# # Attention residual of the second batch: accumulating DMA only on odd pairs, their normalization deferred by one trip, and the `x1` and `xp` buffers reassigned

A Trainium2 kernel in Tile, reviewed for correctness before it was run.

## The reference

~~~python
import numpy as np
import jax
import jax.numpy as jnp
def _softmax(x, axis=-1):
    return jax.nn.softmax(x, axis=axis)
def _gelu(x):
    return jax.nn.gelu(x, approximate=True)
def _silu(x):
    return jax.nn.silu(x)
def _sigmoid(x):
    return jax.nn.sigmoid(x)
def _layernorm(x, axis=-1, eps=1e-5):
    m = jnp.mean(x, axis=axis, keepdims=True)
    v = jnp.var(x, axis=axis, keepdims=True)
    return (x - m) / jnp.sqrt(v + eps)
def _scatter_add(tgt, idx, src, axis=0):
    return tgt.at[idx].add(src)
def _segment_sum(src, seg, n):
    return jax.ops.segment_sum(src, seg, n)
kernel_name = 'mk_conv_seq_d2_conv_nhwc64_d47880'
def setup_inputs(seed: int = 0):
    np.random.seed(seed)
    _w = jnp.asarray
    def _rec_inputs():
        import jax
        import jax.numpy as jnp
        _gk = jax.random.key(seed)
        x = -0.0003929 + 0.9999 * jax.random.normal(jax.random.fold_in(_gk, 1), (4, 512, 128, 64), jnp.float32)
        return x
    x = _rec_inputs()
    def _L0_conv_setup():
        import jax, jax.numpy as jnp
        import numpy as np
        from jax import lax
        F_DIM, H_DIM, D_STATE, KS = (128, 64, 64, 3)
        D = F_DIM * H_DIM
        FFN_MULT = 4
        B, T = (4, 512)
        def layernorm(x, g, b, eps=1e-05):
            m = jnp.mean(x, axis=-1, keepdims=True)
            v = jnp.mean((x - m) ** 2, axis=-1, keepdims=True)
            return (x - m) * lax.rsqrt(v + eps) * g + b
        def _forward(x, ln_attn_g, ln_attn_b, Wk, Wv, Wr, Wo, w_decay, ln_freq_g, ln_freq_b, freq_W, freq_b, ln_time_g, ln_time_b, time_W, time_b, time_ln_g, time_ln_b, ffn_W1, ffn_b1, ffn_W2, ffn_b2):
            b, t, f, h = x.shape
            d = f * h
            xn = layernorm(x.reshape(b, t, d), ln_attn_g, ln_attn_b)
            k = xn @ Wk
            v = xn @ Wv
            r = jax.nn.sigmoid(xn @ Wr)
            decay = jnp.exp(-jnp.exp(w_decay))
            kv = jnp.swapaxes(k * v, 0, 1)
            def step(s, kv_t):
                s = decay * s + kv_t
                return (s, s)
            _, states = lax.scan(step, jnp.zeros((b, D_STATE), x.dtype), kv)
            states = jnp.swapaxes(states, 0, 1)
            attn = r * states @ Wo
            x = x + attn.reshape(b, t, f, h)
            xn = layernorm(x.reshape(b, t, d), ln_freq_g, ln_freq_b).reshape(b, t, f, h)
            xc = jnp.swapaxes(xn, 2, 3).reshape(b * t, h, f)
            fo = lax.conv_general_dilated(xc, freq_W, (1,), 'SAME', dimension_numbers=('NCH', 'OIH', 'NCH'))
            fo = jax.nn.gelu(fo + freq_b[None, :, None])
            fo = jnp.swapaxes(fo.reshape(b, t, h, f), 2, 3)
            x = x + fo
            xn = layernorm(x.reshape(b, t, d), ln_time_g, ln_time_b)
            xt = jnp.swapaxes(xn, 1, 2)
            to = lax.conv_general_dilated(xt, time_W, (1,), [(KS - 1, 0)], dimension_numbers=('NCH', 'OIH', 'NCH'), feature_group_count=d)
            to = to + time_b[None, :, None]
            to = layernorm(jnp.swapaxes(to, 1, 2), time_ln_g, time_ln_b)
            x = x + to.reshape(b, t, f, h)
            mid = jax.nn.gelu(x @ ffn_W1 + ffn_b1)
            x = x + (mid @ ffn_W2 + ffn_b2)
            return x
        key = jax.random.key(seed)
        ks = jax.random.split(key, 12)
        sc = 0.02
        return {'x': jax.random.normal(ks[0], (B, T, F_DIM, H_DIM), jnp.float32), 'ln_attn_g': jnp.ones((D,), jnp.float32), 'ln_attn_b': jnp.zeros((D,), jnp.float32), 'ln_freq_g': jnp.ones((D,), jnp.float32), 'ln_freq_b': jnp.zeros((D,), jnp.float32), 'ln_time_g': jnp.ones((D,), jnp.float32), 'ln_time_b': jnp.zeros((D,), jnp.float32), 'Wk': jax.random.normal(ks[1], (D, D_STATE), jnp.float32) * sc, 'Wv': jax.random.normal(ks[2], (D, D_STATE), jnp.float32) * sc, 'Wr': jax.random.normal(ks[3], (D, D_STATE), jnp.float32) * sc, 'Wo': jax.random.normal(ks[4], (D_STATE, D), jnp.float32) * sc, 'w_decay': jax.random.normal(ks[5], (D_STATE,), jnp.float32) * 0.5, 'freq_W': jax.random.normal(ks[6], (H_DIM, H_DIM, KS), jnp.float32) * sc, 'freq_b': jnp.zeros((H_DIM,), jnp.float32), 'time_W': jax.random.normal(ks[7], (D, 1, KS), jnp.float32) * 0.1, 'time_b': jnp.zeros((D,), jnp.float32), 'time_ln_g': jnp.ones((D,), jnp.float32), 'time_ln_b': jnp.zeros((D,), jnp.float32), 'ffn_W1': jax.random.normal(ks[8], (H_DIM, H_DIM * FFN_MULT), jnp.float32) * sc, 'ffn_b1': jnp.zeros((H_DIM * FFN_MULT,), jnp.float32), 'ffn_W2': jax.random.normal(ks[9], (H_DIM * FFN_MULT, H_DIM), jnp.float32) * sc, 'ffn_b2': jnp.zeros((H_DIM,), jnp.float32)}
    _L0_conv_all = _L0_conv_setup()
    _L0_conv_in = {k: v for k, v in _L0_conv_all.items() if k in ('ln_attn_g', 'ln_attn_b', 'ln_freq_g', 'ln_freq_b', 'ln_time_g', 'ln_time_b', 'Wk', 'Wv', 'Wr', 'Wo', 'w_decay', 'freq_W', 'freq_b', 'time_W', 'time_b', 'time_ln_g', 'time_ln_b', 'ffn_W1', 'ffn_b1', 'ffn_W2', 'ffn_b2', )}
    del _L0_conv_all
    def _L1_conv_setup():
        import jax, jax.numpy as jnp
        import numpy as np
        KERNEL = 25
        NUM_MODES = 128
        def _moving_average(x, k):
            if k <= 1:
                return x
            left = k - 1 - (k - 1) // 2
            right = (k - 1) // 2
            xpad = jnp.concatenate([jnp.broadcast_to(x[:, :1], (x.shape[0], left) + x.shape[2:]), x, jnp.broadcast_to(x[:, -1:], (x.shape[0], right) + x.shape[2:])], axis=1)
            c = jnp.cumsum(xpad, axis=1)
            c = jnp.concatenate([jnp.zeros_like(c[:, :1]), c], axis=1)
            return (c[:, k:] - c[:, :-k]) / k
        key = jax.random.key(seed)
        k1, k2, k3 = jax.random.split(key, 3)
        B, T, N, C, M = (8, 512, 128, 64, NUM_MODES)
        x = jax.random.normal(k1, (B, T, N, C), dtype=jnp.float32)
        bound = float(np.sqrt(6.0 / (M + M)))
        w_real = jax.random.uniform(k2, (C, M, M), jnp.float32, -bound, bound)
        w_imag = jax.random.uniform(k3, (C, M, M), jnp.float32, -bound, bound)
        return {'x': x, 'w_real': w_real, 'w_imag': w_imag}
    _L1_conv_all = _L1_conv_setup()
    _L1_conv_in = {k: v for k, v in _L1_conv_all.items() if k in ('w_real', 'w_imag', )}
    del _L1_conv_all
    return {
        "x": x,
        "L0_conv_ln_attn_g": _L0_conv_in["ln_attn_g"],
        "L0_conv_ln_attn_b": _L0_conv_in["ln_attn_b"],
        "L0_conv_ln_freq_g": _L0_conv_in["ln_freq_g"],
        "L0_conv_ln_freq_b": _L0_conv_in["ln_freq_b"],
        "L0_conv_ln_time_g": _L0_conv_in["ln_time_g"],
        "L0_conv_ln_time_b": _L0_conv_in["ln_time_b"],
        "L0_conv_Wk": _L0_conv_in["Wk"],
        "L0_conv_Wv": _L0_conv_in["Wv"],
        "L0_conv_Wr": _L0_conv_in["Wr"],
        "L0_conv_Wo": _L0_conv_in["Wo"],
        "L0_conv_w_decay": _L0_conv_in["w_decay"],
        "L0_conv_freq_W": _L0_conv_in["freq_W"],
        "L0_conv_freq_b": _L0_conv_in["freq_b"],
        "L0_conv_time_W": _L0_conv_in["time_W"],
        "L0_conv_time_b": _L0_conv_in["time_b"],
        "L0_conv_time_ln_g": _L0_conv_in["time_ln_g"],
        "L0_conv_time_ln_b": _L0_conv_in["time_ln_b"],
        "L0_conv_ffn_W1": _L0_conv_in["ffn_W1"],
        "L0_conv_ffn_b1": _L0_conv_in["ffn_b1"],
        "L0_conv_ffn_W2": _L0_conv_in["ffn_W2"],
        "L0_conv_ffn_b2": _L0_conv_in["ffn_b2"],
        "L1_conv_w_real": _L1_conv_in["w_real"],
        "L1_conv_w_imag": _L1_conv_in["w_imag"],
    }
def reference(x, L0_conv_ln_attn_g, L0_conv_ln_attn_b, L0_conv_ln_freq_g, L0_conv_ln_freq_b, L0_conv_ln_time_g, L0_conv_ln_time_b, L0_conv_Wk, L0_conv_Wv, L0_conv_Wr, L0_conv_Wo, L0_conv_w_decay, L0_conv_freq_W, L0_conv_freq_b, L0_conv_time_W, L0_conv_time_b, L0_conv_time_ln_g, L0_conv_time_ln_b, L0_conv_ffn_W1, L0_conv_ffn_b1, L0_conv_ffn_W2, L0_conv_ffn_b2, L1_conv_w_real, L1_conv_w_imag):
    import jax
    import jax.numpy as jnp
    def _L0_conv_ref(x, ln_attn_g, ln_attn_b, ln_freq_g, ln_freq_b, ln_time_g, ln_time_b, Wk, Wv, Wr, Wo, w_decay, freq_W, freq_b, time_W, time_b, time_ln_g, time_ln_b, ffn_W1, ffn_b1, ffn_W2, ffn_b2):
        import jax, jax.numpy as jnp
        import numpy as np
        from jax import lax
        F_DIM, H_DIM, D_STATE, KS = (128, 64, 64, 3)
        D = F_DIM * H_DIM
        FFN_MULT = 4
        B, T = (4, 512)
        def layernorm(x, g, b, eps=1e-05):
            m = jnp.mean(x, axis=-1, keepdims=True)
            v = jnp.mean((x - m) ** 2, axis=-1, keepdims=True)
            return (x - m) * lax.rsqrt(v + eps) * g + b
        def _forward(x, ln_attn_g, ln_attn_b, Wk, Wv, Wr, Wo, w_decay, ln_freq_g, ln_freq_b, freq_W, freq_b, ln_time_g, ln_time_b, time_W, time_b, time_ln_g, time_ln_b, ffn_W1, ffn_b1, ffn_W2, ffn_b2):
            b, t, f, h = x.shape
            d = f * h
            xn = layernorm(x.reshape(b, t, d), ln_attn_g, ln_attn_b)
            k = xn @ Wk
            v = xn @ Wv
            r = jax.nn.sigmoid(xn @ Wr)
            decay = jnp.exp(-jnp.exp(w_decay))
            kv = jnp.swapaxes(k * v, 0, 1)
            def step(s, kv_t):
                s = decay * s + kv_t
                return (s, s)
            _, states = lax.scan(step, jnp.zeros((b, D_STATE), x.dtype), kv)
            states = jnp.swapaxes(states, 0, 1)
            attn = r * states @ Wo
            x = x + attn.reshape(b, t, f, h)
            xn = layernorm(x.reshape(b, t, d), ln_freq_g, ln_freq_b).reshape(b, t, f, h)
            xc = jnp.swapaxes(xn, 2, 3).reshape(b * t, h, f)
            fo = lax.conv_general_dilated(xc, freq_W, (1,), 'SAME', dimension_numbers=('NCH', 'OIH', 'NCH'))
            fo = jax.nn.gelu(fo + freq_b[None, :, None])
            fo = jnp.swapaxes(fo.reshape(b, t, h, f), 2, 3)
            x = x + fo
            xn = layernorm(x.reshape(b, t, d), ln_time_g, ln_time_b)
            xt = jnp.swapaxes(xn, 1, 2)
            to = lax.conv_general_dilated(xt, time_W, (1,), [(KS - 1, 0)], dimension_numbers=('NCH', 'OIH', 'NCH'), feature_group_count=d)
            to = to + time_b[None, :, None]
            to = layernorm(jnp.swapaxes(to, 1, 2), time_ln_g, time_ln_b)
            x = x + to.reshape(b, t, f, h)
            mid = jax.nn.gelu(x @ ffn_W1 + ffn_b1)
            x = x + (mid @ ffn_W2 + ffn_b2)
            return x
        return _forward(x, ln_attn_g, ln_attn_b, Wk, Wv, Wr, Wo, w_decay, ln_freq_g, ln_freq_b, freq_W, freq_b, ln_time_g, ln_time_b, time_W, time_b, time_ln_g, time_ln_b, ffn_W1, ffn_b1, ffn_W2, ffn_b2)
    def _L1_conv_ref(x, w_real, w_imag):
        import jax, jax.numpy as jnp
        import numpy as np
        KERNEL = 25
        NUM_MODES = 128
        def _moving_average(x, k):
            if k <= 1:
                return x
            left = k - 1 - (k - 1) // 2
            right = (k - 1) // 2
            xpad = jnp.concatenate([jnp.broadcast_to(x[:, :1], (x.shape[0], left) + x.shape[2:]), x, jnp.broadcast_to(x[:, -1:], (x.shape[0], right) + x.shape[2:])], axis=1)
            c = jnp.cumsum(xpad, axis=1)
            c = jnp.concatenate([jnp.zeros_like(c[:, :1]), c], axis=1)
            return (c[:, k:] - c[:, :-k]) / k
        B, T, N, C = x.shape
        M = w_real.shape[-1]
        trend = _moving_average(x, KERNEL)
        seasonal = x - trend
        xf = jnp.fft.rfft(seasonal, axis=1)
        xs = xf[:, :M]
        W = w_real + 1j * w_imag
        ys = jnp.einsum('bmnc,cmk->bknc', xs, W)
        F = T // 2 + 1
        yf = jnp.concatenate([ys, jnp.zeros((B, F - M, N, C), dtype=ys.dtype)], axis=1)
        filt = jnp.fft.irfft(yf, n=T, axis=1)
        return trend + filt
    def _gn(v, G=32, eps=1e-5):
        B_, H_, W_, C_ = v.shape
        g = v.reshape(B_, H_, W_, G, C_ // G)
        m = jnp.mean(g, axis=(1, 2, 4), keepdims=True)
        s = jnp.var(g, axis=(1, 2, 4), keepdims=True)
        return ((g - m) / jnp.sqrt(s + eps)).reshape(v.shape)
    def _ln_c(v, eps=1e-6):
        m = jnp.mean(v, axis=-1, keepdims=True)
        s = jnp.var(v, axis=-1, keepdims=True)
        return (v - m) / jnp.sqrt(s + eps)
    def _ln_t(v, eps=1e-5):
        m = jnp.mean(v, axis=-1, keepdims=True)
        s = jnp.var(v, axis=-1, keepdims=True)
        return (v - m) / jnp.sqrt(s + eps)
    def _to_tokens(v):
        B_, H_, W_, C_ = v.shape
        return v.reshape(B_, H_ * W_, C_)
    def _from_tokens(t, like):
        return t.reshape(like.shape)
    x = _L0_conv_ref(x, L0_conv_ln_attn_g, L0_conv_ln_attn_b, L0_conv_ln_freq_g, L0_conv_ln_freq_b, L0_conv_ln_time_g, L0_conv_ln_time_b, L0_conv_Wk, L0_conv_Wv, L0_conv_Wr, L0_conv_Wo, L0_conv_w_decay, L0_conv_freq_W, L0_conv_freq_b, L0_conv_time_W, L0_conv_time_b, L0_conv_time_ln_g, L0_conv_time_ln_b, L0_conv_ffn_W1, L0_conv_ffn_b1, L0_conv_ffn_W2, L0_conv_ffn_b2)
    x = _L1_conv_ref(x, L1_conv_w_real, L1_conv_w_imag)
    return x
~~~

## The kernel before

This version passed the check below.

Parts that the change does not touch are left out, as marked.

~~~python
from contextlib import ExitStack
import numpy as np
import concourse.bass as bass
import concourse.tile as tile
from concourse import mybir
from concourse.masks import make_identity
from concourse._compat import with_exitstack
F32 = mybir.dt.float32
AF = mybir.ActivationFunctionType
ALU = mybir.AluOpType
PSUM = bass.MemoryType.PSUM
DRAM = bass.MemoryType.DRAM
P = 128
T = 512
NF = 128
H = 64
D = NF * H
NCH = D // P
SL = 512
NS = D // SL
NPR = NCH // 2
NT = T // P
S = 64
FF = 4 * H
M = 128
KMA = 25
HALO = KMA // 2
TURN = 16
MODES = np.concatenate([np.arange(0, M, 4), np.arange(2, M, 4), np.arange(1, M, 2)])
IMAG = np.roll(MODES, H)
HALVES = np.arange(D).reshape(-1, 2, 2, 2, H)
HALVES[:, 1] = HALVES[:, 1, :, ::-1].copy()
HALVES = HALVES.reshape(D)
EPS = 1e-5
# ... lines 35 to 60 left out
):
    B = x.shape[0]
    dram = ctx.enter_context(tc.tile_pool(name="dram", bufs=1, space=DRAM))
    x4 = [dram.tile([T, D], F32, tag=f"x4_{b}", name=f"x4_{b}") for b in range(B)]
# ... lines 65 to 67 left out
def layer0(ctx, tc, dram, x, xt, vecs, wkvr, wo, wdec, wconv, fbias, w1, fb1, w2, fb2, x4):
    nc = tc.nc
    B = x.shape[0]
    x2d = [dram.tile([NCH, P, T], F32, tag=f"x2_{b}", name=f"x2_{b}") for b in range(B)]
    tod = [dram.tile([NCH, P, T], F32, tag=f"to_{b}", name=f"to_{b}") for b in range(B)]
    cgd = dram.tile([NCH, 2, P], F32, tag="cgd", name="cgd")
    decay = ctx.enter_context(tc.tile_pool(name="decay", bufs=1))
    fr = ctx.enter_context(tc.tile_pool(name="fr", bufs=3))
    const = ctx.enter_context(tc.tile_pool(name="const", bufs=1))
    bk = ctx.enter_context(tc.tile_pool(name="bk", bufs=2))
    rowp = ctx.enter_context(tc.tile_pool(name="rowp", bufs=1))
    tiny = ctx.enter_context(tc.tile_pool(name="tiny", bufs=2))
    ps_a = ctx.enter_context(tc.tile_pool(name="ps_a", bufs=1, space=PSUM))
    ps_c = ctx.enter_context(tc.tile_pool(name="ps_c", bufs=1, space=PSUM))
    ps_s = ctx.enter_context(tc.tile_pool(name="ps_s", bufs=1, space=PSUM))
    ps_m = ctx.enter_context(tc.tile_pool(name="ps_m", bufs=1, space=PSUM))
    ps_p = ctx.enter_context(tc.tile_pool(name="ps_p", bufs=1, space=PSUM))
    def two(pool, tag):
        return pool.tile([P, 2, SL], F32, tag=tag, name=tag)
    ident = const.tile([P, P], F32, name="ident")
    make_identity(nc, ident)
    mhalf = const.tile([P, NT], F32, name="mhalf")
    nc.gpsimd.memset(mhalf, -0.5)
    ones = const.tile([P, 32], F32, name="ones")
    nc.gpsimd.memset(ones, 1.0)
    pick = const.tile([P, 2], F32, name="pick")
# ... lines 94 to 96 left out
    onesd = const.tile([P, 1], F32, name="onesd")
    nc.gpsimd.memset(onesd, 1.0 / D)
    def load(name, src):
        t = const.tile(list(src.shape), F32, name=name)
# ... lines 101 to 110 left out
    sel = const.tile([P, 2, 2, S], F32, name="sel")
# ... lines 112 to 116 left out
    decb = decay.tile([P, T], F32, name="decb")
    nc.vector.tensor_copy(decb, dec.to_broadcast([P, T]))
    cgr = const.tile([P, NPR, H], F32, name="cgr")
    at_one = const.tile([P, 2], F32, name="at_one")
    nc.vector.tensor_reduce(at_one[:, 0:1], ident.rearrange("p (q k) -> p q k", k=32)[:, :, 1], mybir.AxisListType.X, ALU.add)
    nc.vector.tensor_scalar(at_one[:, 1:2], at_one[:, 0:1], -1.0, 1.0, ALU.mult, ALU.add)
    tb_all = vec[:, TB, :]
    fix = vec[:, G3 : B3 + 1, :].rearrange("p k c -> p c k")
    AHEAD = 14
# ... lines 126 to 130 left out
    def prepare():
        both = rowp.tile([P, SL], F32, tag="rg", name="both")[:, 0:P].rearrange("p (k c) -> p k c", k=2)
        pcs = two(ps_c, "c"), two(ps_m, "m")
        for k, v in ((0, G2), (1, B2)):
            for r in range(2):
# ... lines 136 to 143 left out
                for q in range(2):
                    j = r if q == 0 else 1 - r
                    for d, n in neighbours(q, 0):
# ... lines 147 to 150 left out
                        nc.tensor.matmul(
                            pcs[r][halves[n], k, first : last + 1 : 4], lhsT=wc_sb[rs, qn, P:],
                            rhs=vec[rs, v, first + d : last + d + 1 : 4], start=False, stop=True,
                            skip_group_check=True,
                        )
# ... lines 156 to 162 left out
        cgt = rowp.tile([P, SL], F32, tag="state", name="cgt")[:, 0:P]
# ... lines 164 to 171 left out
        t012 = rowp.tile([P, SL], F32, tag="rg", name="t012")[:, 0 : 3 * NCH].rearrange("p (k c) -> p k c", k=3)
        t0, t1, t2 = t012[:, 0, :], t012[:, 1, :], t012[:, 2, :]
        nc.vector.tensor_tensor(t0, vec[:, W0, :], vec[:, B3, :], ALU.mult)
        nc.vector.tensor_tensor(t1, vec[:, W1, :], vec[:, B3, :], ALU.mult)
        nc.vector.tensor_tensor(t1, t1, t0, ALU.add)
        nc.vector.tensor_tensor(t2, vec[:, W2, :], vec[:, B3, :], ALU.mult)
        nc.vector.tensor_tensor(t2, t2, t1, ALU.add)
        nc.vector.tensor_tensor(tb_all, vec[:, TB, :], t2, ALU.add)
        for k in (W0, W1, W2):
            nc.vector.tensor_tensor(vec[:, k, :], vec[:, k, :], vec[:, G3, :], ALU.mult)
        nc.vector.tensor_scalar_mul(fix[:, :, 0], t1, -1.0)
        nc.vector.tensor_scalar_mul(fix[:, :, 1], t0, -1.0)
# ... lines 184 to 187 left out
    def cols(name):
        return tiny.tile([P, NT], F32, tag=name, name=name)
# ... lines 190 to 203 left out
    def finish(st, bank, tag):
        s_sb = rowp.tile([P, SL], F32, tag="s", name="s_sb")
# ... lines 206 to 213 left out
        me = tiny.tile([P, NT, 2], F32, tag=f"me{tag}", name="me")
        nc.vector.tensor_copy(me.rearrange("p t k -> p (t k)"), pm[:, 0 : 2 * NT])
        return me[:, :, 0], me[:, :, 1]
    def moments(mean, square, tag):
        var, rs, mrs = cols(f"var{tag}"), cols(f"rs{tag}"), cols(f"mrs{tag}")
        nc.vector.tensor_tensor(var, mean, mean, ALU.mult)
        nc.vector.tensor_tensor(var, square, var, ALU.subtract)
        rsqrt(rs, var)
        nc.vector.tensor_tensor(mrs, mean, rs, ALU.mult)
        return rs, mrs
    def rows(bank, a, b, names):
        both = rowp.tile([P, 2, SL], F32, tag=names, name=names)
# ... lines 226 to 230 left out
        return both[:, 0, :], both[:, 1, :]
    def pair_of(row):
        return row.unsqueeze(1).to_broadcast([P, 2, SL])
    def load_x(b, i):
        xp = fr.tile([P, 2, SL], F32, tag="xp", name="xp")
        nc.sync.dma_start(xp, xt[b, 2 * i : 2 * i + 2].rearrange("c p t -> p c t"))
        return xp
    def spare(tag, n):
        return fr.tile([P, 2, n], F32, tag=tag, name=tag, bufs={"z": 4, "wx": 2}.get(tag, 3))
# ... lines 240 to 243 left out
    def of_p():
        return ps_p.tile([P, SL], F32, tag="p", name="p")
# ... lines 246 to 253 left out
    free_s = [True]
    feeding = [False]
    held = [False]
    narrowly = set()
    unscanned = [True]
    def project(b):
        pa = two(ps_m, "m") if b == 1 else two(ps_a, "a")
        held[0] = b == 1
        if b == 0:
            psum_w = ps_p.tile([P, SL], F32, tag="p", name="psum_w")
        stt = rowp.tile([P, NT, NS, 6], F32, tag="stt", name="stt")
# ... lines 265 to 270 left out
        def statistics(i, xk):
            s, h = i // 2, i % 2 * 2
            for t in range(2):
                stats = nc.vector.bn_stats(stt[:, h + t, s, :], xk[:, t, :])
                if b > 1:
                    tc.keep_in_program_order(stats)
        def weights(i):
            if i < NPR:
                w = spare("wx", 4 * S + SL).rearrange("p k n -> p (k n)")[:, 0 : 16 * S]
                w = w.rearrange("p (c s) -> p c s", c=4)
                nc.sync.dma_start(w, wkvr[2 * i : 2 * i + 4, :, 0 : 4 * S].rearrange("c p s -> p c s"))
                for k in range(2):
                    ws[i + k] = w[:, 2 * k : 2 * k + 2, :]
        def scale_weights(i, wq, pinned=False):
            for j in range(2):
                w = wq[:, j, 0 : 3 * S]
                scaled = nc.vector.tensor_scalar_mul(w, w, vec[:, G1, 2 * i + j : 2 * i + j + 1])
                if pinned:
                    tc.keep_in_program_order(scaled)
        ws, xps, xks = {}, {}, {}
        if b > 1:
            weights(0)
            scale_weights(0, ws[0])
            xps[0] = load_x(b, 0)
        for i in range(NPR):
            first, last = i == 0, i == NPR - 1
            if b > 1:
                xks[i] = token_major(i, two(bk, "sq" if i % 2 else "x2"))
                if i % 2 == 0:
                    weights(i + 2)
                if not last:
                    xps[i + 1] = load_x(b, i + 1)
                wq, xp = ws.pop(i), xps.pop(i)
                for k in (i - 2, NPR - 2, NPR - 1) if last else (i - 2,):
                    if k in xks:
                        statistics(k, xks.pop(k))
            else:
                if unscanned[0]:
                    wq, xk = two(fr, "x1")[:, :, 0 : 4 * S + 3], spare("z", SL)
                else:
                    both = spare("wx", 4 * S + SL)
                    wq, xk = both[:, :, 0 : 4 * S], both[:, :, 4 * S :]
                n = 4 * S + 2 * (b == 0)
                nc.sync.dma_start(wq[:, :, 0 : n], wkvr[2 * i : 2 * i + 2, :, 0 : n].rearrange("c p s -> p c s"))
                xp = load_x(b, i)
                statistics(i, token_major(i, xk))
            if b == 0:
# ... lines 318 to 325 left out
            if b < 2:
                scale_weights(i, wq)
            elif not last:
                scale_weights(i + 1, ws[i + 1], True)
            for j in range(2):
                for k in range(2):
                    nc.tensor.matmul(
                        pa[:, k, :], lhsT=wq[:, j, k * P : (k + 1) * P], rhs=xp[:, j, :],
                        start=first and j == 0, stop=last and j == 1,
                    )
                yield 1.0
        kvrg = rowp.tile([P, 2, SL], F32, tag="kvrg", name="kvrg")
        nc.scalar.copy(kvrg, pa)
        held[0] = False
        projected[b] = (kvrg, stt, psum_w) if b == 0 else (kvrg, stt)
    def scan(b):
        kvrg, stt, *left = projected.pop(b)
        bank = of_p if b == 1 else of_a
        rs, sq = cols("rs1"), cols("sq1")
        mean = cols("mean1")
        var = cols("var1")
        mv = tiny.tile([P, NT, 2], F32, tag="mv", name="mv")
        for t in range(NT):
            nc.vector.bn_aggr(mv[:, t, :], stt[:, t, :, :])
        nc.vector.tensor_copy(mean, mv[:, :, 0])
        nc.vector.tensor_tensor(sq, mean, mean, ALU.mult)
        nc.vector.tensor_tensor(sq, sq, mv[:, :, 1], ALU.add)
        nc.vector.tensor_copy(var, mv[:, :, 1])
        rsqrt(rs, var)
        if b == 0:
            psum_w, = left
            w_sb = rowp.tile([P, SL], F32, tag="rg", name="w_sb")
            nc.vector.tensor_copy(w_sb[0 : S + 2, 0 : 4 * S + 3], psum_w[0 : S + 2, 0 : 4 * S + 3])
            twice = rowp.tile([P, SL], F32, tag="state", name="twice")
            t4 = twice[S : S + 2, 0 : 6 * S].rearrange("p (q i s) -> p q i s", i=2, s=S)
            for i in range(2):
                nc.vector.tensor_copy(t4[:, :, i, :], w_sb[S : S + 2, 0 : 3 * S].rearrange("p (q s) -> p q s", s=S))
            pw = bank()
            for q in range(3):
                nc.tensor.matmul(
                    pw[:, 2 * q : 2 * q + 2], lhsT=twice[S : S + 2, 2 * S * q : 2 * S * (q + 1)],
                    rhs=ident[S : S + 2, S : S + 2], start=True, stop=True,
                )
            pq = pw[:, P : P + S + 3]
            nc.tensor.matmul(
                pq, lhsT=sel[0:S, 0, :, :].rearrange("p i s -> p (i s)"), rhs=w_sb[0:S, 3 * S : 4 * S + 3],
                start=True, stop=True,
            )
            gw = sums["gw"] = const.tile([P, 3], F32, name="gw")
            bw = sums["bw"] = const.tile([P, 3], F32, name="bw")
            pw3 = pw[:, 0:6].rearrange("p (q k) -> p q k", k=2)
            nc.vector.tensor_scalar_mul(gw, pw3[:, :, 0], -1.0)
            nc.vector.tensor_copy(bw, pw3[:, :, 1])
            qo = sums["qo"] = const.tile([P, S + 1], F32, name="qo")
            nc.vector.tensor_copy(qo[S:P, 0:S], pq[S:P, 0:S])
            nc.vector.tensor_scalar_mul(qo[S:P, S:], pq[S:P, S + 2 :], 1.0 / D)
        gw, bw, qo = sums["gw"], sums["bw"], sums["qo"]
        rb, mb = yield from rows(bank, rs, mean, "rm" if b > 1 else "rm3")
        if b == 0:
            kv = two(fr, "x1")
        else:
            kv = spare("wx", 4 * S + SL)[:, :, 0:SL]
        for k in range(2):
            pk = bank()
            nc.tensor.matmul(
                pk, lhsT=sel[:, k, :, :].rearrange("p i s -> p (i s)"), rhs=kvrg[:, 0, :],
                start=True, stop=True,
            )
            nc.vector.scalar_tensor_tensor(kv[:, k, :], mb, gw[:, k : k + 1], pk, ALU.mult, ALU.add)
            nc.vector.tensor_tensor(kv[:, k, :], kv[:, k, :], rb, ALU.mult)
            yield CHAIN
        pr = bank()
        nc.tensor.matmul(
            pr, lhsT=sel[0:S, 0, :, :].rearrange("p i s -> p (i s)"), rhs=kvrg[0:S, 1, :],
            start=True, stop=True,
        )
        rg = rowp.tile([P, SL], F32, tag="rg", name="rg")
        nc.vector.scalar_tensor_tensor(rg, mb, gw[:, 2:3], pr, ALU.mult, ALU.add)
        nc.vector.tensor_tensor(rg, rg, rb, ALU.mult)
        nc.scalar.activation(rg, rg, AF.Sigmoid, bias=bw[:, 2:3])
        nc.vector.tensor_scalar(kv[:, 1, :], kv[:, 1, :], bw[:, 1:2], None, ALU.add)
        nc.vector.scalar_tensor_tensor(kv[:, 0, :], kv[:, 0, :], bw[:, 0:1], kv[:, 1, :], ALU.add, ALU.mult)
        state = rowp.tile([P, SL], F32, tag="state", name="state")
        nc.vector.tensor_tensor_scan(state, decb, kv[:, 0, :], 0.0, ALU.mult, ALU.add)
        rst = rowp.tile([P, SL], F32, tag="rst", name="rst", bufs=2)
        nc.vector.tensor_tensor(rst, rg, state, ALU.mult)
        yield CHAIN
        pq = bank()
        nc.tensor.matmul(pq[S:P, :], lhsT=qo[S:P, 0:S], rhs=rst[S:P, :], start=True, stop=True)
        hs = rowp.tile([P, SL], F32, tag="rg", name="hs")
        nc.vector.scalar_tensor_tensor(hs[S:P, :], kvrg[S:P, 1, :], 2.0, pq[S:P, :], ALU.mult, ALU.add)
        nc.vector.tensor_tensor(hs[S:P, :], hs[S:P, :], rst[S:P, :], ALU.mult)
        yield CHAIN
        pe = bank()
        for t in range(NT):
            tt = slice(t * P, (t + 1) * P)
            nc.tensor.matmul(pe[:, t : t + 1], lhsT=rst[S:P, tt], rhs=qo[S:P, S:], start=True, stop=True)
            nc.tensor.matmul(pe[:, NT + t : NT + t + 1], lhsT=hs[S:P, tt], rhs=onesd[S:P, :], start=True, stop=True)
        mean2 = cols("mean2")
        nc.vector.tensor_tensor(mean2, pe[:, 0:NT], mean, ALU.add)
        nc.vector.tensor_tensor(sq, pe[:, NT : 2 * NT], sq, ALU.add)
        rs, mrs = moments(mean2, sq, 2)
        scanned[b] = rst, rs, mrs
        unscanned[0] = False
        yield CHAIN
    def attend_and_convolve(b):
        rst, rs, mrs = scanned.pop(b)
        rb, mb = yield from rows(of_a, rs, mrs, "rm4" if b == 1 else "rm")
        nc.vector.tensor_scalar(mb, mb, at_one[:, 1:2], at_one[:, 0:1], ALU.mult, ALU.add)
        x1s, zs, ws, waiting = {}, {}, {}, {}
        by_dma = b == 1
        late = 3 if by_dma else 2
        def attend(i):
            if not by_dma:
                xp = load_x(b, i)
            wo_sb = fr.tile([P, P], F32, tag="wo", name="wo_sb")
            nc.sync.dma_start(wo_sb, wo[:, i, :])
            at = two(ps_a, "a")
            for j in range(2):
                js = slice(j * S, (j + 1) * S)
                nc.tensor.matmul(at[:, j, :], lhsT=wo_sb[js, :], rhs=rst[js, :], start=True, stop=True)
            x1 = x1s[i] = spare("xp" if by_dma and i % 2 else "x1", SL)
            if by_dma:
                nc.scalar.copy(x1, at)
                nc.gpsimd.dma_start(x1, xt[b, 2 * i : 2 * i + 2].rearrange("c p t -> p c t"), accum_op=ALU.add)
            else:
                nc.vector.tensor_tensor(x1, at, xp, ALU.add)
            z = fr.tile([P, 2, SL], F32, tag="z", name="z", bufs=4)
            for j in range(2):
                zs[2 * i + j] = z[:, j, :]
            nc.vector.tensor_tensor(z, x1, pair_of(rb), ALU.mult)
        def scaled(i):
            wcs = fr.tile([P, 2, P + H], F32, tag="wcs", name="wcs")
            for j in range(2):
                c = 2 * i + j
                ws[c] = wcs[:, j, :]
                nc.scalar.mul(wcs[:, j, :], wc_sb[:, i % 2, :], vec[:, G2, c : c + 1])
        def convolve(i):
            cv = c_bank() if i % 2 or held[0] else two(ps_m, "m")
            for h in range(2):
                for j in range(2):
                    q = 32 * (2 * h + j)
                    nc.tensor.matmul(
                        cv[h * H : (h + 1) * H, j, :], lhsT=cgr[q : q + 2, i, :], rhs=mb[q : q + 2, :],
                        start=True, stop=False,
                    )
            for j in range(2):
                c = 2 * i + j
                for n, h in neighbours(i % 2, c):
                    if 0 <= n < NCH:
                        rs = halves[rows_of(n // 2 % 2, n - c)]
                        nc.tensor.matmul(
                            cv[halves[h], j, :], lhsT=ws[n][rs, P:], rhs=zs[n][rs, :], start=False, stop=False
                        )
            for j in range(2):
                c = 2 * i + j
                nc.tensor.matmul(cv[:, j, :], lhsT=ws[c][:, 0:P], rhs=zs[c], start=False, stop=True)
            nc.scalar.activation(cv, cv, AF.Gelu_apprx_tanh)
            x2 = two(bk, "x2")
            nc.vector.tensor_tensor(x2, cv, x1s.pop(i), ALU.add)
            nc.gpsimd.dma_start(x2d[b][2 * i : 2 * i + 2].rearrange("c p t -> p c t"), x2)
            sq2 = bk.tile([P, 2, SL], F32, tag="sq", name="sq2")
            nc.scalar.activation(sq2, x2, AF.Square)
            for c in (2 * i - 2, 2 * i - 1):
                zs.pop(c, None)
                ws.pop(c, None)
            if i + 2 < NPR:
                scaled(i + 2)
            waiting[i] = x2, sq2
        for i in range(NPR + late + 1):
            while begin[attend_and_convolve] < b + (min(i, 3) - 3) / 4:
                yield BLOCKED
            if i < 2:
                scaled(i)
            if i < NPR:
                attend(i)
                yield 1.0
            if late <= i < NPR + late:
                convolve(i - late)
                yield 5.0
            while i == 3 and feeding[0]:
                yield BLOCKED
            if i == 3:
                st = ps_s.tile([P, SL], F32, tag="s", name="st")
                free_s[0] = False
            if i > late:
                add_up(st, i - late - 1, *waiting.pop(i - late - 1), i == late + 1, i == NPR + late)
                yield 1.0
            if b == 0 and i >= NPR and i < NPR + 2:
                begin[attend_and_convolve] = b + (0.25 if i == NPR else 0.75)
        begin[attend_and_convolve], free_s[0] = b + 1, True
        mean3, sq3 = yield from finish(st, of_a, 3)
        carried[b] = moments(mean3, sq3, 3)
    def fetch(tag, src, b, i):
        t = bk.tile([P, 2, SL], F32, tag=tag, name=tag, bufs=3 if tag == "kx" else 2)
        nc.sync.dma_start(t, src[b][2 * i : 2 * i + 2].rearrange("c p t -> p c t"))
        return t
    def normed(b, i, x2, xr, rb, mb, pinned=False):
        nc.sync.dma_start(x2, x2d[b][2 * i : 2 * i + 2].rearrange("c p t -> p c t"))
        first = nc.vector.tensor_tensor(xr, x2, pair_of(rb), ALU.mult)
        if pinned:
            tc.keep_in_program_order(first)
        nc.vector.tensor_tensor(xr, xr, pair_of(mb), ALU.subtract)
    def tapped(b, i, xr, to, pinned=False):
        for j in range(2):
            c = slice(2 * i + j, 2 * i + j + 1)
            nc.scalar.activation(
                to[:, j, :], xr[:, j, :], AF.Identity, bias=tb_all[:, c], scale=vec[:, W2, c]
            )
            for k, w in ((1, W1), (2, W0)):
                tap = nc.vector.scalar_tensor_tensor(
                    to[:, j, k:], xr[:, j, : SL - k], vec[:, w, c], to[:, j, k:], ALU.mult, ALU.add
                )
                if pinned and j == 0 and k == 1:
                    tc.keep_in_program_order(tap)
        cc = slice(2 * i, 2 * i + 2)
        nc.gpsimd.tensor_tensor(to[:, :, 0:2], to[:, :, 0:2], fix[:, cc, :], ALU.add)
        nc.gpsimd.dma_start(tod[b][cc].rearrange("c p t -> p c t"), to)
    def convolve_ahead(b, bank):
        rb, mb = yield from rows(bank, *carried[b], "rm3")
        ahead[b] = rb, mb
        for i in range(AHEAD):
            xr = spare("x1", SL)
            normed(b, i, xr, xr, rb, mb, True)
            yield
            tapped(b, i, xr, spare("z", SL), True)
            yield
    def convolve_time(b):
        bank = of_a if b == B - 1 else of_p
        made = AHEAD if b in ahead else 0
        moment = carried.pop(b)
        if made:
            rb, mb = ahead.pop(b)
        else:
            rb, mb = yield from rows(bank, *moment, "rm" if b == B - 1 else "rm3")
        st = bank()
        waiting, added = [], 0
        n = NPR - made
        for k in range(n + 2):
            while waiting and waiting[0][0] == k - 2:
                add_up(st, 0, *waiting.pop(0)[1:], added == 0, added == NPR - 1)
                added += 1
            if k < n:
                if b == B - 1:
                    x2, xr, to, sq = spare("xp", SL), spare("x1", SL), spare("z", SL), two(bk, "sq")
                else:
                    x2 = bk.tile([P, 2, SL], F32, tag="kx", name="x2", bufs=3)
                    xr, to = two(bk, "kd"), bk.tile([P, 2, SL], F32, tag="k3", name="to", bufs=3)
                    sq = bk.tile([P, 2, SL], F32, tag="sq4", name="sq4", bufs=2)
                normed(b, made + k, x2, xr, rb, mb, made > 0 and k < 4)
                tapped(b, made + k, xr, to)
                nc.scalar.activation(sq, to, AF.Square)
                waiting.append((k, to, sq))
                i = k * made // n
                if i != (k + 1) * made // n:
                    to = fetch("kh", tod, b, i)
                    sq = bk.tile([P, 2, SL], F32, tag="mid", name="sq5", bufs=4)
                    nc.scalar.activation(sq, to, AF.Square)
                    waiting.append((k, to, sq))
            yield 7.0 * (NPR + 2) / (n + 2)
        mean, sq = yield from finish(st, bank, 4)
        causal[b] = moments(mean, sq, 4)
    def residual(b, i):
        rb, mb = scale[b]
        x2 = fetch("kx", x2d, b, i)
        to = fetch("kh", tod, b, i)
        d = two(bk, "kd")
        nc.vector.tensor_tensor(d, to, pair_of(rb), ALU.mult)
        nc.vector.tensor_tensor(d, d, pair_of(mb), ALU.subtract)
        return x2, d
    def add_residual(b, i, x2, d):
        x3 = spare("z", SL) if b == B - 1 and i < 2 else bk.tile([P, 2, SL], F32, tag="k3", name="x3", bufs=3)
        for j in range(2):
            c = slice(2 * i + j, 2 * i + j + 1)
            tc.keep_in_program_order(nc.scalar.activation(
                d[:, j, :], d[:, j, :], AF.Identity, bias=vec[:, B4, c], scale=vec[:, G4, c]
            ))
# ... lines 603 to 611 left out
    def feed_forward(b):
# ... lines 613 to 615 left out
        turn = [0]
        while not free_s[0]:
            yield BLOCKED
        feeding[0] = True
# ... lines 620 to 622 left out
        def widen(i, q):
# ... lines 624 to 631 left out
            mid = mids[i, q] = bk.tile([P, 2, SL], F32, tag="mid", name="mid", bufs=4)
            nc.scalar.activation(mid, pm, AF.Gelu_apprx_tanh, bias=fb1_sb[:, q : q + 1])
        def narrow(i, q):
            if q == 0:
                sums2[i] = of_p(), ps_s.tile([P, SL], F32, tag="s", name="pb")
# ... lines 637 to 646 left out
            if lag > 1:
                pair = spare("wx", 4 * S + SL)[:, :, 0:SL]
                x4s[i] = [pair[:, j, :] for j in range(2)]
            else:
                x4s[i] = [bk.tile([P, SL], F32, tag="x4t", name="x4t", bufs=3) for _ in range(2)]
            for j, pa in enumerate(sums2.pop(i)):
                nc.vector.scalar_tensor_tensor(x4s[i][j], pa, fb2_sb, x3[:, j, :], ALU.add, ALU.add)
        def store(i):
# ... lines 655 to 659 left out
            if i % 2 == 0:
                obs[s] = bk.tile([P, NT, SL], F32, tag="ob", name="ob")
# ... lines 662 to 672 left out
        done = 0.0
        quarter = 2.25 * (NPR + 1) / (NPR + lag)
        widen(0, 0)
        widen(0, 1)
        for i in range(NPR + lag):
            if i >= lag:
                store(i - lag)
            for q in range(4):
                done += quarter
                if i < NPR:
                    if q < 2:
                        widen(i, q + 2)
                    elif i + 1 < NPR:
                        widen(i + 1, q - 2)
                    if i + 2 < NPR and q == 1:
                        coming = residual(b, i + 2)
                    if i + 2 < NPR and q == 3:
                        x3s[i + 2] = add_residual(b, i + 2, *coming)
                    narrow(i, q)
                if q == 3 and b + 2 < B and i > 1:
                    early = early or convolve_ahead(b + 1, lambda: unit()[:, 0, :])
                    next(early, None)
                if q == 3 or narrowly:
                    yield done
                    done = 0.0
        feeding[0] = False
    CHAIN = 6.0
    BLOCKED = -1.0
    def run(b, stages):
        for stage, share in stages:
            for weight in stage(b):
                if weight == CHAIN or stage is attend_and_convolve:
                    narrowly.add((stage, b))
                elif weight != BLOCKED:
                    narrowly.discard((stage, b))
                yield BLOCKED if weight == BLOCKED else weight * share / whole[stage]
            narrowly.discard((stage, b))
    def in_turn(leads, *pairs):
        at, running = [0.0, 0.0], [None, None]
        def step(k):
            n = int(at[k])
            b, *stages = pairs[n][k]
            if running[k] is None:
                first = stages[0][0]
                if first in needed and b not in needed[first]:
                    return False
                running[k] = run(b, stages)
            share = next(running[k], None)
            if share == BLOCKED:
                return False
            if share is None:
                running[k] = None
# ... lines 725 to 728 left out
        while min(at) < len(pairs):
            n = int(at[0])
            lead = leads[n] + (leads[n + 1] - leads[n]) * (at[0] - n) if n < len(pairs) else 0.0
            k = 1 if at[1] < at[0] + lead else 0
            if at[k] >= len(pairs) or not step(k):
                step(1 - k)
    def nothing(b):
        yield 1.0
    J, Z, A, C, O, F = project, scan, attend_and_convolve, convolve_time, open_feed, feed_forward
    begin[A] = 0
    needed = {A: scanned, C: carried, O: causal, F: opened}
    whole = {
        J: 2.0 * NPR, Z: 7 * CHAIN, A: 7.0 * NPR + 3 * CHAIN, C: 7.0 * (NPR + 2) + 3 * CHAIN, O: 4 * CHAIN,
        F: 9.0 * (NPR + 1), nothing: 1.0,
    }
    with tc.manual_schedule(engines={nc.tensor.engine}):
# ... lines 745 to 759 left out
def layer1(ctx, tc, x4, wri, dftv, dftd, dfte, idfte, idfto, avg, avgh, out):
    nc = tc.nc
    B = len(x4)
    CG = 4
    G = 2
    dft = ctx.enter_context(tc.tile_pool(name="dft", bufs=1))
    io = ctx.enter_context(tc.tile_pool(name="io", bufs=2))
    const = ctx.enter_context(tc.tile_pool(name="const1", bufs=1))
    spec = ctx.enter_context(tc.tile_pool(name="spec", bufs=1))
    ps = ctx.enter_context(tc.tile_pool(name="ps", bufs=4, space=PSUM))
    def load(pool, eng, name, src):
        t = pool.tile(list(src.shape), F32, name=name)
# ... lines 772 to 780 left out
    def bank(tag):
        return ps.tile([P, SL], F32, tag=tag, name=tag)
# ... lines 783 to 791 left out
    def slab(b, s):
        xin = io.tile([P, NT, SL], F32, tag="big", name="xin", bufs=5)
# ... lines 794 to 797 left out
    def shifted_slab(b, s):
        xin = io.tile([P, NT, SL], F32, tag="big", name="xin", bufs=5)
# ... lines 800 to 804 left out
    def transform(b, xf):
        for g in range(NS // 2):
            edge = io.tile([P, SL], F32, tag="edge", name="edge")
            uv, ev, pf = [], [], []
            for k in range(2):
# ... lines 810 to 817 left out
                u = io.tile([P, 2, SL], F32, tag="uv0", name="u")
                v = io.tile([P, 2, SL], F32, tag="uv1", name="v")
                nc.vector.tensor_tensor(v, xin[:, 0:2, :], xin[:, 2:4, :], ALU.subtract)
                nc.vector.tensor_tensor(u, xin[:, 0:2, :], xin[:, 2:4, :], ALU.add)
                t = io.tile([P, 2, SL], F32, tag="ev", name="ev")
# ... lines 823 to 827 left out
            for k in range(2):
                for i in range(2):
                    for r in range(2):
                        h = 1 - r
                        nc.tensor.matmul(
                            pf[k][r][h * H : (h + 1) * H, :], lhsT=dftd_sb[:, i, r, :], rhs=uv[k][:, i, :],
                            start=(i == 0), stop=False,
                        )
            for k in range(2):
                for i in range(2):
                    for r in range(2):
                        q = r * H + i * H // 2
                        nc.tensor.matmul(
                            pf[k][r][q : q + H // 2, :], lhsT=dftv_sb[:, i, r, :], rhs=ev[k][:, i, :],
                            start=True, stop=False,
                        )
            for k in range(2):
                for r in range(2):
                    at = slice(k * H + 32 * r, k * H + 32 * r + 2 * TURN)
                    for h in range(2):
                        hs = slice(h * H, (h + 1) * H)
                        nc.tensor.matmul(
                            pf[k][r][hs, :], lhsT=dfte_sb[at, hs], rhs=edge[at, :] if k + r else first,
                            start=False, stop=True,
                        )
            for k in range(2):
# ... lines 854 to 856 left out
    def mix(xf):
        xc = xf.rearrange("p b r (a c l) -> p b r a c l", c=H, l=2)
        for g in range(H // CG):
            w = io.tile([P, CG, 2, 2, M], F32, tag="big", name="w", bufs=5)
            nc.sync.dma_start(w, wri[:, g * CG : (g + 1) * CG, :, :, :])
            w4 = w[:, :, 1, 0, :].rearrange("p c (n i m) -> p c n i m", n=2, i=2)[:, :, :, 0, :]
            for t in (w4, w[:, :, 1, 1, 0:H]):
                nc.gpsimd.tensor_scalar(t, t, -1.0, 0.0, ALU.mult, ALU.add)
            for q in range(CG // 2):
                c0 = g * CG + 2 * q
                py = [bank("b"), bank("b")]
                for r in range(2):
                    for j in range(2):
                        o = py[r][:, j * G * NF : (j + 1) * G * NF]
                        nc.tensor.matmul(
                            o, lhsT=w[:, 2 * q + j, 0, r, :], rhs=xc[:, :, 0, :, c0 + j, :], start=True,
                            stop=False,
                        )
                        nc.tensor.matmul(
                            o, lhsT=w[:, 2 * q + j, 1, r, :], rhs=xc[:, :, 1, :, c0 + j, :],
                            start=False, stop=True,
                        )
                for r in range(2):
# ... lines 880 to 885 left out
    def invert(b, xf):
        halves = {}
        def waves(s):
# ... lines 889 to 895 left out
            even = io.tile([P, 2, SL], F32, tag="ev", name="even")
            two = io.tile([P, SL], F32, tag="even", name="two")
# ... lines 898 to 901 left out
            for i in range(2):
                pm = io.tile([P, 2, SL], F32, tag=f"uv{i}", name="pm")
# ... lines 904 to 906 left out
        def trends(s):
            c = slice(s * SL, (s + 1) * SL)
            xin = slab(b, s)
            halo = io.tile([P, SL], F32, tag="edge", name="halo")
# ... lines 911 to 918 left out
            for j in range(NT):
                nc.tensor.matmul(po[j], lhsT=avg_sb[:, j, :], rhs=xin[:, j, :], start=True, stop=False)
            for j in range(NT):
                at = slice(32 * j, 32 * j + (HALO if j in (0, NT - 1) else 2 * HALO))
                nc.tensor.matmul(po[j], lhsT=avgh_sb[at, :], rhs=halo[at, :], start=False, stop=True)
            pm = halves.pop(s)
            for j in range(NT):
# ... lines 926 to 932 left out
    with tc.manual_schedule(engines={nc.tensor.engine}):
        for b0 in range(0, B, G):
            xf = spec.tile([P, G, 2, D], F32, tag="xf", name="xf")
# ... lines 936 to 980 left out
def _inputs(x, i):
# ... lines 982 to 987 left out
    wkvr = [i["Wk"], i["Wv"], i["Wr"], i["Wo"].T, i["ln_attn_g"][:, None], i["ln_attn_b"][:, None]]
    wo = i["Wo"][:, HALVES].reshape(S, NPR, 2, P).transpose(2, 0, 1, 3)
    taps = i["freq_W"].transpose(2, 1, 0)
    wconv = np.zeros((P, 2, 3 * H), np.float32)
# ... lines 992 to 1003 left out
    a = {
# ... lines 1005 to 1007 left out
        "wkvr": np.concatenate(wkvr, axis=1)[HALVES].reshape(NCH, P, 4 * S + 2),
        "wo": wo.reshape(P, NPR, P),
        "wdec": np.concatenate([i["w_decay"]] * 2)[:, None],
        "wconv": wconv,
# ... lines 1012 to 1020 left out
def kernel(**inputs):
# ... lines 1022 to 1025 left out
    arrays = _inputs(x, given)
    nc = _bacc.Bacc("TRN2", target_bir_lowering=False, num_devices=1)
    args = [nc.dram_tensor(f"in_{n}", v.shape, F32, kind="ExternalInput").ap() for n, v in arrays.items()]
    args.append(nc.dram_tensor("out_0", (x.shape[0], T, D), F32, kind="ExternalOutput").ap())
# ... lines 1030 to 1034 left out
~~~

## The change

For batch 1, `attend` used to add the input to every pair's attention output with an accumulating DMA. The new version does this for odd pairs only; even pairs load `xp` and add on the Vector engine, so the load is split between the two paths. The multiply by `rb` moves into `normalize`, and for an odd pair it is issued one trip later and kept in program order, so that the Vector engine need not stand waiting for the DMA. All residual tiles now use the `x1` tag, which leaves `xp` for the loads.

~~~diff
--- before.py
+++ after.py
@@ -435,26 +435,33 @@
         x1s, zs, ws, waiting = {}, {}, {}, {}
         by_dma = b == 1
         late = 3 if by_dma else 2
         def attend(i):
-            if not by_dma:
+            added = by_dma and i % 2 == 1
+            if not added:
                 xp = load_x(b, i)
             wo_sb = fr.tile([P, P], F32, tag="wo", name="wo_sb")
             nc.sync.dma_start(wo_sb, wo[:, i, :])
             at = two(ps_a, "a")
             for j in range(2):
                 js = slice(j * S, (j + 1) * S)
                 nc.tensor.matmul(at[:, j, :], lhsT=wo_sb[js, :], rhs=rst[js, :], start=True, stop=True)
-            x1 = x1s[i] = spare("xp" if by_dma and i % 2 else "x1", SL)
-            if by_dma:
+            x1 = x1s[i] = fr.tile([P, 2, SL], F32, tag="x1", name="x1")
+            if added:
                 nc.scalar.copy(x1, at)
                 nc.gpsimd.dma_start(x1, xt[b, 2 * i : 2 * i + 2].rearrange("c p t -> p c t"), accum_op=ALU.add)
             else:
                 nc.vector.tensor_tensor(x1, at, xp, ALU.add)
+                normalize(i)
+            if i and by_dma and not added:
+                normalize(i - 1, True)
+        def normalize(i, pinned=False):
             z = fr.tile([P, 2, SL], F32, tag="z", name="z", bufs=4)
             for j in range(2):
                 zs[2 * i + j] = z[:, j, :]
-            nc.vector.tensor_tensor(z, x1, pair_of(rb), ALU.mult)
+            product = nc.vector.tensor_tensor(z, x1s[i], pair_of(rb), ALU.mult)
+            if pinned:
+                tc.keep_in_program_order(product)
         def scaled(i):
             wcs = fr.tile([P, 2, P + H], F32, tag="wcs", name="wcs")
             for j in range(2):
                 c = 2 * i + j
@@ -499,8 +506,10 @@
                 scaled(i)
             if i < NPR:
                 attend(i)
                 yield 1.0
+            elif i == NPR and by_dma:
+                normalize(NPR - 1, True)
             if late <= i < NPR + late:
                 convolve(i - late)
                 yield 5.0
             while i == 3 and feeding[0]:
~~~

## The check

The check is the build for the chip, then a run in the instruction-level simulator with its race detector on. The run must end, and the outputs must be finite and agree with the reference within bounds. The ways it can end:

A. it passes
B. a data race: two accesses to the same memory (SBUF, PSUM or DRAM) that nothing orders, a PSUM bank conflict among them
C. a semaphore race: a wait that different increments can meet, or an increment or clear that is not ordered with a wait and can change what the wait sees
D. deadlock or hang: instructions wait on each other for ever, whether the build finds the cycle, the simulator stops, or the run times out
E. NaN or inf turns up in an output or on the way
F. wrong values: finite, but they differ from the reference by more than the check allows
G. a read of memory that was never written or still holds another tile's data, or an access out of bounds
H. the build refuses the kernel: no space, an operand or instruction that the hardware rules do not allow, or a check of the builder such as low-precision accumulation
I. the chip stops the program with an error

## The review, before the run

**Coverage of `zs` and `x1s` (safe).** For `b == 1`, even trips call `normalize(i)` and then `normalize(i - 1, True)`. Trip `NPR` adds `normalize(31, True)`. Every pair is normalized once. `convolve(i)` reads z of pairs i-1, i and i+1. `convolve(0)` runs on trip 3 and z1 is made on trip 2. `convolve(30)` runs on trip 33 and z31 is made on trip 32. `x1s.pop(i)` comes on trip i+3, after `normalize(i)`. Other batches keep their old order and unpinned products.

**Accumulating DMA (safe).** `nc.scalar.copy(x1, at)`, the DMA with `accum_op=ALU.add`, the product and the add in `convolve` all touch one tile, so Tile orders them. The DMA is issued from GpSimd, which the Trainium skill's "DMA: Bandwidth & Descriptors" requires for accumulation. Even pairs use the `load_x` path that other batches already use.

**Numerics, shapes, space (safe).** The sum is the same on either path. No tag grows, and PSUM tags are unchanged.

**`x1` slots (doubtful).** `fr` has `bufs=3`. Before, odd pairs of batch 1 lived in `xp` and even pairs in `x1`, six slots in all. Now every pair uses three. With `late = 3`, x1(i) is first written in `attend(i)`, but x1(i-3) is read last by `nc.vector.tensor_tensor(x2, cv, x1s.pop(i), ALU.add)` in `convolve(i-3)`, later in the same trip. Four are live in program order. Alone this is only a stall: `convolve(i-3)` does not need x1(i), and its matmuls follow the matmuls of `attend(i)` without needing their evacuation.

**`z` slots and order (doubtful).** There are four slots, and z(i-1) is released only after `convolve(i)`. First writes in code order are now z0, z2, z1, z4, z3, z6, z5. On trip 4:

- z0, z2 and z1 are live, and z0 is needed until `convolve(1)`, which follows `attend(4)`.
- z4 is the next `z` to be written and takes the fourth slot; z3 needs a fifth.
- z4 also needs x1(4), whose slot belongs to x1(1) until `convolve(1)` has added it.

Without a pin this resolves: `convolve(1)` needs only z0, z1 and z2, all present, and z4 and z3 follow.

**The pin (least trusted place).** `tc.keep_in_program_order(product)` is applied to z3. The surrounding `tc.manual_schedule(engines={nc.tensor.engine})` keeps matmuls in code order. Earlier pins on Vector and Scalar work, such as `convolve_ahead` paced between feed-forward matmuls, may mean that a pinned instruction takes its place among those matmuls. If so, z3 must be scheduled before the matmuls of `convolve(1)`, and a cycle closes:

- z3 (pinned) waits for z4, an earlier first write of the same tag, and for z0's slot.
- z4 waits for x1(4), which waits for x1(1)'s slot.
- x1(1) and z0 are released only by `convolve(1)`.
- The matmuls of `convolve(1)` stand behind z3 in the kept order.

Trip 2 does not show it: three `x1` and three `z` tiles fit. Trip 4 of batch 1 is the first place. Calling `normalize(i - 1, True)` before `normalize(i)` would give z3 the free fourth slot and let the unpinned z4 wait.

The remaining doubt is the pin's exact meaning. If it orders only pinned Vector instructions among themselves, or only holds z3 back without holding matmuls behind it, the build finishes and the result is right. Pins in the passing version never sat on a first write that needed a slot released by later matmuls, so they do not decide it.

**Races.** Semaphores come from Tile, and the change adds no manual one.

Chances: A 0.30, B 0.02, C 0.01, D 0.60, E 0.01, F 0.02, G 0.01, H 0.02, I 0.01

Forecast: D

## The result

The version deadlocked.

~~~text
DeadlockException: Deadlock detected!
Tile x2_2854 (needed by I-2858, InstDMACopy from kernel.py::533) is waiting for a slot of tag 'kx' of pool 'bk' (bufs=3); all of that tag's slots are held by x2_2697, x2_2745, x2_2802.
Tile wx_4321 (needed by I-4322, InstDMACopy from kernel.py::281) is waiting for a slot of tag 'wx' (without tag= or offset=, a tile's tag is its name) of pool 'fr' (bufs=2); all of that tag's slots are held by wx_4283, wx_4291.
Tile wcs_2643 (needed by I-2644, InstActivation from kernel.py::469) is waiting for a slot of tag 'wcs' (without tag= or offset=, a tile's tag is its name) of pool 'fr' (bufs=3); all of that tag's slots are held by wcs_2512, wcs_2562, wcs_2596.
Tile xp_2983 (needed by I-2984, InstDMACopy from kernel.py::236) is waiting for a slot of tag 'xp' (without tag= or offset=, a tile's tag is its name) of pool 'fr' (bufs=3); all of that tag's slots are held by xp_2663, xp_2765, xp_2874.
Tile a_2611 (needed by I-2612, InstMatmult from kernel.py::210) is waiting for a slot of tag 'a' (without tag= or offset=, a tile's tag is its name) of pool 'ps_a' (bufs=1); all of that tag's slots are held by a_2605.
Tile x1_2608 (needed by I-2609, InstTensorCopy from kernel.py::450) is waiting for a slot of tag 'x1' (without tag= or offset=, a tile's tag is its name) of pool 'fr' (bufs=3); all of that tag's slots are held by x1_2530, x1_2543, x1_2573.
Tile wo_sb_2822 (needed by I-2823, InstDMACopy from kernel.py::443) is waiting for a slot of tag 'wo' of pool 'fr' (bufs=3); all of that tag's slots are held by wo_sb_2665, wo_sb_2717, wo_sb_2767.
If the tiles on a line above must be live at the same time, raise bufs= for their tag or give some of them another tag.
  line 1039, in kernel: with tile.TileContext(nc) as tc:
~~~

## The repair

A later version passed the same check. Against the failing version:

~~~diff
--- before.py
+++ after.py
@@ -439,19 +439,20 @@
             added = by_dma and i % 2 == 1
             if not added:
                 xp = load_x(b, i)
             wo_sb = fr.tile([P, P], F32, tag="wo", name="wo_sb")
             nc.sync.dma_start(wo_sb, wo[:, i, :])
             at = two(ps_a, "a")
             for j in range(2):
                 js = slice(j * S, (j + 1) * S)
                 nc.tensor.matmul(at[:, j, :], lhsT=wo_sb[js, :], rhs=rst[js, :], start=True, stop=True)
-            x1 = x1s[i] = fr.tile([P, 2, SL], F32, tag="x1", name="x1")
+            x1 = spare("wx", 4 * S + SL)[:, :, 0:SL] if added else spare("x1", SL)
+            x1s[i] = x1
             if added:
                 nc.scalar.copy(x1, at)
                 nc.gpsimd.dma_start(x1, xt[b, 2 * i : 2 * i + 2].rearrange("c p t -> p c t"), accum_op=ALU.add)
             else:
                 nc.vector.tensor_tensor(x1, at, xp, ALU.add)
                 normalize(i)
             if i and by_dma and not added:
                 normalize(i - 1, True)
         def normalize(i, pinned=False):
~~~

## Why

**The lines at fault.** All residual tiles of batch 1 now come from `fr.tile([P, 2, SL], F32, tag="x1", name="x1")`, a tag with three slots. Before, `spare("xp" if by_dma and i % 2 else "x1", SL)` spread them over two tags, six slots.

With `late = 3`, x1(i) is first written in `attend(i)`. If it takes over x1(i-3)'s slot, it must wait for `x1s.pop(i)` in `convolve(i-3)`, which comes later in the same trip. Between the two stands `yield 1.0`, where the other lane may issue matmuls.

**Which trip.** Tiles and instructions share one counter. Take wcs_2512 as `scaled(1)` of batch 1:

- Two multiplies, eight numbers for `attend(1)` and seven up to the tile of `attend(2)` give x1_2530 = x1(2).
- x1_2543 is x1(3), with two numbers over for the other lane. `convolve(0)` with three neighbour matmuls leads to wcs_2562 = `scaled(2)`.
- The `st` tile and `attend(4)` lead to x1_2573 = x1(4).
- `convolve(1)` with four neighbour matmuls leads to wcs_2596 = `scaled(3)`.
- Four matmuls in `add_up` put `attend(5)` at a_2605, x1_2608 and copy I-2609.

The neighbour, `c_bank` and `add_up` counts are inferred, their bodies being hidden, but the numbers named in this list then fit.

**The cycle, in code order.** x1(2), x1(3) and x1(4) hold the slots. Then come:

1. the matmuls of `attend(5)` into a_2605;
2. the copy I-2609 from a_2605 into x1_2608;
3. I-2612 from line 210, inside `finish`, into a_2611;
4. `convolve(2)`, starting at 2626 if its 17 numbers run up to wcs_2643.

The `finish` is batch 0's `finish(st, of_a, 3)`. Batch 0 sets `begin[attend_and_convolve]` to 1 just before it, which lets trip 3 of batch 1 start.

I-2612 waits for tag `a`, one slot, held by a_2605. That slot is freed by I-2609, which waits for an `x1` slot. The next one to be freed is x1(2)'s, after the add of `convolve(2)`. Its matmuls stand behind I-2612, because `tc.manual_schedule(engines={nc.tensor.engine})` keeps the Tensor engine in code order. The circle is closed.

wcs_2643 agrees: it waits while pair 1's wcs_2512, which `convolve(2)` still reads, is held. The `kx`, `xp` and `wo` lines are work queued behind the cycle; the `wx` line, much later in code order, looks the same.

Trips 3 and 4 only stalled. x1(4) holds a slot, so x1(1) was released and `convolve(1)` got through its add.

**The repair.** The line `x1 = spare("wx", 4 * S + SL)[:, :, 0:SL] if added else spare("x1", SL)` puts odd pairs into `wx` (two slots) and leaves even pairs three `x1` slots. At `attend(5)` the odd tiles needed are x1(3) and x1(5); x1(1) was last read by `convolve(1)`, one trip earlier in code order. The evacuation of `at` no longer depends on a later convolution, so a_2605 is freed and I-2612 can run. Even pairs have room to spare: with three slots x1(i) takes over that of x1(i-6), last read in trip i-3. This cures the dependency rather than silencing a check.

`x1s[i] = x1` is mere rewriting. The pins, the `z` slots and the order of the two `normalize` calls are unchanged in the passing version, so by themselves they do not deadlock.

**Not settled.** Lines 206 to 213 are hidden, so what `finish` does around line 210 is inferred. Whether a larger `bufs` for `x1` would fit was not run.

## On a chip

No program left the build, so nothing was shown on a chip. The circular wait is more than a checker's objection: with these slots and this matmul order the engines would wait on one another for ever, the unsatisfiable set of waits that the Trainium skill's "Debugging Trainium Hangs" lists as a cause of hangs.

## The review in hindsight

The letter was right and the mechanism wrong. The review found the shortage, "Four are live in program order", and made it a link of its own cycle, but held it harmless alone: "Alone this is only a stall: `convolve(i-3)` does not need x1(i), and its matmuls follow the matmuls of `attend(i)` without needing their evacuation."

That assumed that nothing else on the Tensor engine comes between `attend(i)` and `convolve(i-3)`. The code printed otherwise: `yield 1.0` follows `attend(i)`, `finish(st, of_a, 3)` of batch 0 runs after `begin[attend_and_convolve]` has released trip 3 of batch 1, and `ps_a` has `bufs=1`. A matmul that needs the evacuated bank could land in that gap.

The blame went to the pin on z3 at trip 4. The tool's numbers put the stop at trip 5, after `convolve(1)` had been scheduled up to its add, and no `z` tile appears in the list. The passing version keeps the same pin and the same order of `normalize` calls, so the suggested swap of those calls aimed at the wrong place.

## What to carry to other kernels

When a change moves tiles to a tag with fewer slots, compare the first write of each tile with the last read of the tile whose slot it will take. If that last read comes later in code order, the write stalls, and so does the release of whatever it evacuates. Then look at every matmul in kept order between the two, those of other interleaved stages at a `yield` included: one that needs the stalled PSUM bank turns the stall into a deadlock if that last read depends on matmuls behind it.
